# A change to a kernel

A Trainium2 kernel in raw Bass. Each change is traced through the code before it is run; then its result is given, and at the end why.

## The inputs

From the reference program:

~~~python
kernel_name = 'mk_xattn_ffn_d1_seqx_r8_72e220'
~~~

The reference program's inputs, by name, type and shape:

~~~text
x: float32 [64, 64, 128]
ctx_1024: float32 [64, 64, 128]
mask_BxS2_ff1: float32 [64, 64]
L0_xattn_wq: float32 [128, 128]
L0_xattn_wk: float32 [128, 128]
L0_xattn_wv: float32 [128, 128]
L0_xattn_ln_gamma: float32 [128]
L0_xattn_ln_beta: float32 [128]
L0_xattn_dense_w: float32 [128, 128]
L0_xattn_dense_b: float32 [128]
L0_ffn_ln1_g: float32 [128]
L0_ffn_ln1_b: float32 [128]
L0_ffn_ln2_g: float32 [128]
L0_ffn_ln2_b: float32 [128]
L0_ffn_Wq: float32 [128, 128]
L0_ffn_bq: float32 [128]
L0_ffn_Wk: float32 [128, 128]
L0_ffn_bk: float32 [128]
L0_ffn_Wv: float32 [128, 128]
L0_ffn_bv: float32 [128]
L0_ffn_Wp: float32 [128, 128]
L0_ffn_bp: float32 [128]
L0_ffn_gate_W: float32 [128, 8]
L0_ffn_gate_b: float32 [8]
L0_ffn_exp_W1: float32 [8, 128, 512]
L0_ffn_exp_b1: float32 [8, 512]
L0_ffn_exp_W2: float32 [8, 512, 128]
L0_ffn_exp_b2: float32 [8, 128]
~~~

## The kernel

This version passes the check below. Parts that the changes do not touch are left out, as marked.

~~~python
from contextlib import ExitStack
import concourse.bass as bass
from concourse import mybir
ALU = mybir.AluOpType
ACT = mybir.ActivationFunctionType
AX = mybir.AxisListType
F32 = mybir.dt.float32
F32R = mybir.dt.float32r
BF16 = mybir.dt.bfloat16
U32 = mybir.dt.uint32
I32 = mybir.dt.int32
P = 128
LANES = (0, 1)
EPS_X = 1e-5
EPS_K = 1e-6
EPS_A = 1e-6
MASKED = -1e30
def xattn_attention_moe(nc: bass.Bass, a, out):
    B, S, D = a["x"].shape
    HEADS = 16
    HD = D // HEADS
    TILES = B * S // P
    T = 4
    N = T * P
    GROUPS = TILES // T
    E, _, H = a["L0_ffn_exp_W1"].shape
    CH = H // P
    BPT = P // S
    HG = HEADS // 2
    UNITS = 2 * T
    SCALE = float(HD) ** -0.5
    TOKENS = B * S
    ROW = D + 2
    FIRST = 6
    BLOCKS = (2 * TOKENS + E * (P - 1)) // P
    SURE = -((E * (P - 1) - 2 * FIRST * N) // P)
    WHOLE = (2 * FIRST * N + E * (P - 1)) // P
    PART_BLOCKS = (SURE, BLOCKS - SURE)
    RESULTS_AT = WHOLE + 5
    LAST, PREV = GROUPS - 1, GROUPS - 2
    REGION = TOKENS + P
    SPARE = E * REGION
    RING = 8
    PAIRS = 2 * TOKENS
# ... lines 45 to 51 left out
    with ExitStack() as ctx:
        def sb(name, shape, dt=F32):
            return ctx.enter_context(nc.sbuf_tensor(name, shape, dt))
        def lanes(name, shape, dt=F32):
            return [sb(f"{name}{u}", shape, dt) for u in LANES]
        def sems(names):
            return [ctx.enter_context(nc.semaphore(n)) for n in names.split()]
        bank = [ctx.enter_context(nc.psum_tensor(f"bank{k}", [P, 512], F32)) for k in range(8)]
# ... lines 60 to 73 left out
        before = sb("before", [P, P], BF16)
# ... lines 75 to 228 left out
        def col(v):
            return v.rearrange("(p o) -> p o", o=1)
        def row(v):
            return v.rearrange("(o n) -> o n", o=1)
        def t4(ap):
            return ap.rearrange("p (t d) -> p t d", t=T)
        def over_d(ap):
            return ap.unsqueeze(2).broadcast_to([P, ap.shape[1], D])
        def over_t(ap):
            return ap.unsqueeze(1).broadcast_to([ap.shape[0], T, ap.shape[1]])
        def half(b):
            return slice(b * S, b * S + S)
# ... lines 241 to 259 left out
        ALL = range(GROUPS)
        AHEAD = 3
        sorted_dram = nc.dram_tensor("sorted_rows", (SPARE + GROUPS * P, ROW), F32, kind="Internal").ap()
        spare_v = sorted_dram[SPARE:SPARE + GROUPS * P, :].rearrange("(m p) c -> p m c", p=P)
        result_dram = nc.dram_tensor("result_rows", (PAIRS, D), F32, kind="Internal").ap()
# ... lines 265 to 267 left out
        def chunk(i):
            end = PART_BLOCKS[0] if i < PART_BLOCKS[0] else BLOCKS
            return min(i + RING, end) if (i - end + PART_BLOCKS[0 if i < PART_BLOCKS[0] else 1]) % RING == 0 else None
# ... lines 271 to 274 left out
        with nc.Block() as block:
            @block.sync
            def _(sp):
# ... lines 278 to 289 left out
                sp.wait_ge(blank_ok, 1)
                sp.dma_start(spare_v, blank[:, :].unsqueeze(1).broadcast_to([P, GROUPS, ROW])).then_inc(moe_loaded, 16)
                for e in range(E):
                    sp.dma_start(w2[:, e, :, :], w2_v[e]).then_inc(moe_loaded, 16)
                    sp.dma_start(b1[:, e, :], b1_v[:, e, :], allow_slow_non_contiguous=True).then_inc(moe_loaded, 16)
                sp.dma_start(b2[:, :, :].rearrange("p e d -> p (e d)"),
                             a["L0_ffn_exp_b2"].rearrange("e d -> (e d)").rearrange("(o n) -> o n", o=1)
                             .broadcast_to([P, E * D])).then_inc(moe_loaded, 16)
                for k in range(GROUPS - 2):
                    sp.wait_ge(cT_ps, k + 1)
# ... lines 300 to 308 left out
                def wait_part(p):
                    for u in LANES:
                        sp.wait_ge(scattered[u], (FIRST, GROUPS)[p] // 2 * 2 * T * 16)
                    if p == 1:
                        sp.wait_ge(blanked, E * 16)
# ... lines 314 to 323 left out
                def load_results(g):
                    for j in range(2):
                        sp.dma_start(first[2 * g + j], result_v[g][j]).then_inc(row_loaded[g], 16)
                for i in range(BLOCKS):
                    if i == 0:
                        wait_part(0)
                        sp.wait_ge(moe_loaded, (2 * E + 2) * 16)
                    if i == PART_BLOCKS[0]:
                        wait_part(1)
# ... lines 333 to 339 left out
                for s in range(RING):
                    sp.wait_ge(returned[s], ((BLOCKS - 1 - s) // RING + 1) * 16)
                for g in range(FIRST, GROUPS):
                    load_results(g)
                sp.wait_ge(stored, 16 * GROUPS)
            @block.tensor
            def _(pe):
# ... lines 347 to 472 left out
                def self_values(k):
                    pe.wait_ge(hT_ok, k + 1)
                    per_tile(F0, h1T[:, :, :].rearrange("p t n -> p (t n)"), wf[:, 2, :]).then_inc(vf_ps, 1)
                def scores(k, n):
                    u, bank_n = k % 2, score_bank[n % 2]
                    if k == 0 and n == 0:
                        pe.wait_ge(consts, 1)
                    if n < 2:
                        pe.wait_ge(qbd_ok, 2 * k + n + 1)
                    if n == 0:
                        pe.wait_ge(km0_ok, k + 1)
                    else:
                        pe.wait_ge(km_ok, k * (UNITS - 1) + n)
                    if k * UNITS + n >= 2:
                        pe.wait_ge(p_ok, k * UNITS + n - 1)
                    pe.matmul(bank_n[:, :], ident_bf[:, :], causal[:, :].unsqueeze(1).broadcast_to([P, HG, S]),
                              start=True, stop=False)
                    pe.matmul(bank_n[:, :], qbd[u][:, n % 2, n // 2, :], km[n % 2][:, :, :],
                              start=False, stop=True).then_inc(s_ps, 1)
                def subtract_max(k, n):
                    pe.wait_ge(mx_ok, k * UNITS + n + 1)
                    pe.matmul(score_bank[n % 2][:, :], neg_ident[:, :],
                              mx[:, n % 2, :].unsqueeze(2).broadcast_to([P, HG, S]),
                              start=False, stop=True, skip_group_check=True).then_inc(sm_ps, 1)
                def probs_T(k, n):
                    pe.wait_ge(p_ok, k * UNITS + n + 1)
                    if k * UNITS + n >= 1:
                        pe.wait_ge(pT_ok, k * UNITS + n)
                    for j in range(4):
                        last = pe.transpose(probT_bank[:, j * P:j * P + P], pr[:, n % 2, j * P:j * P + P], ident[:, :])
                    last.then_inc(pT_ps, 1)
                def probs_values(k, n):
                    u, t = k % 2, n // 2
                    pe.wait_ge(pT_ok, k * UNITS + n + 1)
                    if n == 0:
                        pe.wait_ge(vbd_ok, k + 1)
                    if n % 2 == 0 and k * T + t >= 1:
                        pe.wait_ge(y_ok, k * T + t)
                    W = 2 * BPT * (HD + 1)
                    for j in range(4):
                        hp = (n % 2) * 4 + j
                        last = pe.matmul(pv_bank[:, hp * W:hp * W + W].rearrange("p (b c) -> p b c", b=BPT),
                                         pT[:, j, :], vbd[u][:, t, :, hp, :], start=True, stop=True)
                    last.then_inc(pv_ps, 1)
                def y_T(k):
                    pe.wait_ge(y_ok, (k + 1) * T)
                    pe.wait_ge(xT_ok, min(k + AHEAD, GROUPS))
                    if k >= 1:
                        pe.wait_ge(rank_ok, k)
                    if k == FIRST:
                        pe.wait_ge(table, 1)
                    transposes(end_bank, y[k % 2]).then_inc(yT_ps, 1)
                def project_out(k):
                    pe.wait_ge(yT_ok, k + 1)
                    per_tile(end_bank, yT, wf[:, 3, :]).then_inc(f_ps, 1)
                def a_T(k):
                    pe.wait_ge(a_ok, k + 1)
                    transposes(end_bank, send[k % 2][:, :, 0, 0:D]).then_inc(aT2_ps, 1)
                def gate_logits(k):
                    pe.wait_ge(h2T_ok, k + 1)
                    lg = end_bank[:, 0:T * E].rearrange("p (t e) -> p t e", t=T)
                    pe.matmul(lg, ones_row[:, :], over_t(gb_row[:, :]), start=True, stop=True)
                    for t in range(T):
                        last = pe.matmul(lg[:, t, :], hgT[:, t, :], gate_w[:, :], start=False, stop=True,
                                         skip_group_check=True)
                    last.then_inc(lg_ps, 1)
                def ranks(k):
                    pe.wait_ge(picked_ok, k + 1)
                    pe.wait_ge(seen_ok, k + 1)
                    pe.wait_ge(lg_ok, k + 1)
                    rk = end_bank[:, 0:T * E].rearrange("p (t e) -> p t e", t=T)
                    pe.matmul(rk, before[:, :], picked[:, :, :], start=True, stop=True)
                    for n in range(1, T):
                        pe.matmul(rk[:, n:T, :], ones_bf[:, :], picked[:, 0:T - n, :], start=False, stop=True,
                                  skip_group_check=True)
                    pe.matmul(rk, ones_bf[:, :], over_t(seen_bf[:, :]), start=False, stop=True,
                              skip_group_check=True).then_inc(rank_ps, 1)
                def count_rows(p):
                    pe.wait_ge(seen_ok, (FIRST + 1, GROUPS + 1)[p])
                    pe.wait_ge(rank_ok, (FIRST, GROUPS)[p])
                    pe.matmul(end_bank[0:1, 0:E], ones_bf[:, 0:1], seen_bf[:, :], start=True, stop=True).then_inc(count_ps, 1)
                turned, hidden, result = bank[0], (bank[2], bank[4], bank[5], bank[6]), (bank[1], bank[3])
                def rows_T(i):
                    s = i % RING
                    pe.wait_ge(row_loaded[s], (i // RING + 1) * 16)
                    if i >= 1:
                        pe.wait_ge(rT_ok, i)
                    pe.transpose(turned[:, 0:P], rows[s][:, 0:D], ident[:, :]).then_inc(rT_ps, 1)
                def middle(i):
                    s = i % RING
                    pe.wait_ge(rT_ok, i + 1)
                    pe.wait_ge(w1_loaded[s % 4], (i // 4 + 1) * 16)
                    if i >= 2:
                        pe.wait_ge(mid_ok, CH * (i - 1))
                    for c in range(CH):
                        last = pe.matmul(hidden[2 * (s % 2) + c // 2][:, c % 2 * P:c % 2 * P + P],
                                         w1[s % 4][:, c * P:c * P + P], hT[s % 2][:, :], start=True, stop=True)
                        if c % 2:
                            last.then_inc(mid_ps, 1)
# ... lines 572 to 581 left out
                def blocks(low, high):
                    for i in range(low, high):
                        if i == PART_BLOCKS[0]:
                            pe.wait_ge(table_ok, 2)
                        if chunk(i):
                            held["experts"], held["at"] = table_part(mybir.EngineType.PE, expert_of, i, E - 1), i
                        if i + 1 < BLOCKS:
                            middle(i + 1)
                        if i + 2 < BLOCKS:
                            rows_T(i + 2)
                        output(i, held["experts"][i - held["at"]])
# ... lines 593 to 694 left out
                probs_T(PREV, 3)
                probs_values(PREV, 2)
                subtract_max(PREV, 4)
                a_T(PREV - 1)
                subtract_max(PREV, 5)
                probs_values(PREV, 3)
                probs_T(PREV, 4)
                gate_logits(PREV - 1)
                scores(PREV, 6)
                probs_T(PREV, 5)
                probs_values(PREV, 4)
                h_T(LAST)
                scores(PREV, 7)
                subtract_max(PREV, 6)
                self_keys(LAST)
                ranks(PREV - 1)
                self_queries(LAST)
                self_values(LAST)
                probs_values(PREV, 5)
                scores(LAST, 0)
                subtract_max(PREV, 7)
                probs_T(PREV, 6)
                count_rows(0)
                scores(LAST, 1)
                subtract_max(LAST, 0)
                probs_values(PREV, 6)
                probs_T(PREV, 7)
                probs_values(PREV, 7)
                probs_T(LAST, 0)
                scores(LAST, 2)
                subtract_max(LAST, 1)
                y_T(PREV)
                probs_T(LAST, 1)
                scores(LAST, 3)
                subtract_max(LAST, 2)
                probs_values(LAST, 0)
                project_out(PREV)
                probs_T(LAST, 2)
                scores(LAST, 4)
                subtract_max(LAST, 3)
                probs_values(LAST, 1)
                probs_T(LAST, 3)
                scores(LAST, 5)
                subtract_max(LAST, 4)
                probs_values(LAST, 2)
                probs_T(LAST, 4)
                scores(LAST, 6)
                subtract_max(LAST, 5)
                probs_values(LAST, 3)
                a_T(PREV)
                probs_T(LAST, 5)
                scores(LAST, 7)
                subtract_max(LAST, 6)
                probs_values(LAST, 4)
                gate_logits(PREV)
                probs_T(LAST, 6)
                subtract_max(LAST, 7)
                probs_values(LAST, 5)
                pe.wait_ge(table_ok, 1)
                pe.wait_ge(moe_loaded, (2 * E + 2) * 16)
                probs_T(LAST, 7)
                probs_values(LAST, 6)
                rows_T(0)
                ranks(PREV)
                probs_values(LAST, 7)
                middle(0)
                rows_T(1)
                blocks(0, 1)
                y_T(LAST)
                blocks(1, 3)
                project_out(LAST)
                blocks(3, 11)
                a_T(LAST)
                blocks(11, 13)
                gate_logits(LAST)
                blocks(13, 17)
                ranks(LAST)
                blocks(17, 20)
                count_rows(1)
                blocks(20, BLOCKS)
            @block.scalar
            def _(act):
                A = nc.scalar.activation
                F0, F1, F2 = front_bank
                def copy_cT(k):
                    act.wait_ge(cT_ps, k + 1)
                    if k >= 1:
                        act.wait_ge(k_ps, k)
                        act.wait_ge(v_ps, k)
                    nc.scalar.copy(cT[:, :], end_bank[:, :]).then_inc(cT_ok, 1)
                def copy_xT(k):
                    act.wait_ge(xT_ps, k + 1)
                    if k >= 1:
                        act.wait_ge(o_ps, k)
                    nc.scalar.copy(xnT[:, :], end_bank[:, :]).then_inc(xT_ok, 1)
                def x_normal(k):
                    u = k % 2
                    act.wait_ge(xoff_ok, k + 1)
# ... lines 793 to 823 left out
                def square_o(k):
# ... lines 825 to 827 left out
                    A(o_sq[:, :], F1[:, :], ACT.Square).then_inc(o2_ok, 1)
                def z_normal(k, tiles=range(T)):
                    u = k % 2
                    act.wait_ge(zoff_ok, k + 1)
                    if k >= 2:
                        act.wait_ge(xa_ok, k - 1)
                    for t in tiles:
                        last = A(zed[u][:, t, :], x1[u][:, t, :], ACT.Identity, bias=z_off[:, t:t + 1], scale=z_rs[:, t:t + 1])
                    if T - 1 in tiles:
                        last.then_inc(z_ok, 1)
# ... lines 838 to 849 left out
                def queries(k, g):
# ... lines 851 to 857 left out
                    last.then_inc(qbd_ok, 1)
                def exp_scores(k, n):
                    act.wait_ge(sm_ps, k * UNITS + n + 1)
                    if k * UNITS + n >= 2:
                        act.wait_ge(pT_ps, k * UNITS + n - 1)
                    A(pr[:, n % 2, :], score_bank[n % 2][:, :], ACT.Exp).then_inc(p_ok, 1)
                def copy_pT(k, n):
                    act.wait_ge(pT_ps, k * UNITS + n + 1)
                    if k * UNITS + n >= 1:
                        act.wait_ge(pv_ps, k * UNITS + n)
                    nc.scalar.copy(pT[:, :, :], probT_bank[:, :].rearrange("p (j q) -> p j q", j=4)).then_inc(pT_ok, 1)
                def copy_yT(k):
                    act.wait_ge(yT_ps, k + 1)
                    nc.scalar.copy(yT[:, :], end_bank[:, :]).then_inc(yT_ok, 1)
                def a_normal(k, tiles=range(T)):
                    u = k % 2
                    act.wait_ge(aoff_ok, k + 1)
                    if k >= 2:
                        act.wait_ge(scattered[u], k // 2 * 2 * T * 16)
                    for t in tiles:
                        last = A(send[u][:, t, 0, 0:D], xa[:, t, :], ACT.Identity, bias=e_off[:, t:t + 1], scale=e_rs[:, t:t + 1])
                    if T - 1 in tiles:
                        last.then_inc(a_ok, 1)
                def copy_h2T(k):
                    act.wait_ge(aT2_ps, k + 1)
                    A(hgT[:, :, :], t4(end_bank[:, :]), ACT.Identity, bias=cols[:, B2], scale=cols[:, G2])\
                        .then_inc(h2T_ok, 1)
                def second_copy(k):
                    act.wait_ge(a_ok, k + 1)
                    nc.scalar.copy(send[k % 2][:, :, 1, 0:D], send[k % 2][:, :, 0, 0:D]).then_inc(copied_ok, 1)
                def tanh_gap(k):
                    act.wait_ge(dl_ok, k + 1)
                    A(dlt[:, :], dlt[:, :], ACT.Tanh, scale=0.5).then_inc(e_ok, 1)
# ... lines 891 to 900 left out
                def blocks(low, high):
                    for i in range(low, high):
                        if i == 0:
                            act.wait_ge(table_ok, 1)
                            act.wait_ge(moe_loaded, (2 * E + 2) * 16)
                        if i == PART_BLOCKS[0]:
                            act.wait_ge(table_ok, 2)
                        if chunk(i):
                            held["experts"], held["at"] = table_part(mybir.EngineType.Activation, expert_of, i, E - 1), i
                        gelu(i, held["experts"][i - held["at"]])
                held = {}
                def beat(b):
# ... lines 913 to 962 left out
                    if b - 3 in ALL:
                        copy_pT(b - 3, 5)
                        exp_scores(b - 3, 6)
                    if b - 2 in ALL:
                        keys(b - 2, 0)
# ... lines 968 to 971 left out
                    if b - 2 in ALL:
                        queries(b - 2, 1)
                    if b - 1 in ALL:
                        square_v(b - 1)
                        copy_xT(b - 1)
                def load_results(g, j):
                    act.dma_start(first[2 * g + j], result_v[g][j]).then_inc(y_loaded[g // 3], 16)
                def store(g):
                    act.wait_ge(out_ok, g + 1)
                    act.dma_start(out_v[g], acc[:, g, :, :]).then_inc(stored, 16)
                for b in range(GROUPS + 2):
                    beat(b)
                exp_scores(PREV, 7)
                copy_pT(PREV, 6)
                exp_scores(LAST, 0)
                copy_pT(PREV, 7)
                copy_pT(LAST, 0)
                exp_scores(LAST, 1)
                z_normal(LAST, (0, 1))
                copy_yT(PREV)
                copy_pT(LAST, 1)
                exp_scores(LAST, 2)
                z_normal(LAST, (2, 3))
                copy_pT(LAST, 2)
                exp_scores(LAST, 3)
                copy_pT(LAST, 3)
                exp_scores(LAST, 4)
                a_normal(PREV, (0, 1))
                copy_pT(LAST, 4)
                a_normal(PREV, (2, 3))
                exp_scores(LAST, 5)
                copy_pT(LAST, 5)
                copy_h2T(PREV)
                exp_scores(LAST, 6)
                second_copy(PREV)
                copy_pT(LAST, 6)
                exp_scores(LAST, 7)
                A(ahead[:, :], ahead[:, :], ACT.Gelu)
                copy_pT(LAST, 7)
                tanh_gap(PREV)
                blocks(0, 2)
                copy_yT(LAST)
                blocks(2, 10)
                a_normal(LAST, (0, 1))
                blocks(10, 11)
                a_normal(LAST, (2, 3))
                blocks(11, 13)
                copy_h2T(LAST)
                blocks(13, 14)
                second_copy(LAST)
                blocks(14, 16)
                tanh_gap(LAST)
                blocks(16, RESULTS_AT)
                for s in range(RING):
                    act.wait_ge(returned[s], ((WHOLE - s) // RING + 1) * 16)
                load_results(0, 0)
                for n in range(1, 2 * FIRST):
                    load_results(n // 2, n % 2)
                    if RESULTS_AT + n - 1 < BLOCKS:
                        blocks(RESULTS_AT + n - 1, RESULTS_AT + n)
                for g in ALL:
                    store(g)
            @block.gpsimd
            def _(pool):
                G = nc.gpsimd
                steps = [0]
                def step(ins):
                    steps[0] += 1
                    ins.then_inc(setup, 1)
                    pool.wait_ge(setup, steps[0])
                def keep(ap, fill, compare, base, pattern, channel):
                    step(G.affine_select(out=ap, in_=ap, compare_op=compare, fill=fill, base=base,
                                         pattern=pattern, channel_multiplier=channel))
                def inv_sqrt(dst, src, n):
                    return G.tensor_tensor(dst, src, minus_half[:, 0:n], ALU.pow)
# ... lines 1047 to 1111 left out
                def scale_k(k):
                    pool.wait_ge(ssk_ok, k + 1)
                    inv_sqrt(rs[:, T:2 * T], ve[:, T:2 * T], T).then_inc(k_rstd, 1)
                def scale_q(k):
                    pool.wait_ge(ssq_ok, k + 1)
                    inv_sqrt(rs[:, 0:T], ve[:, 0:T], T).then_inc(q_rstd, 1)
# ... lines 1118 to 1136 left out
                def z_bias(k):
                    pool.wait_ge(z_ok, k + 1)
                    G.tensor_tensor(zed[k % 2][:, :, :], zed[k % 2][:, :, :], over_t(bp_b[:, :]), ALU.add).then_inc(zb_ok, 1)
# ... lines 1140 to 1148 left out
                def a_scale(k):
                    pool.wait_ge(a_var, k + 1)
                    inv_sqrt(e_rs[:, :], e_ve[:, :], T).then_inc(a_rstd, 1)
                def keep_residual(k):
                    pool.wait_ge(xa_ok, k + 1)
                    G.tensor_tensor(acc[:, k, :, :], x1[k % 2][:, :, :], xa[:, :, :], ALU.add).then_inc(res_ok, 1)
                def scatter(k, n):
                    u = k % 2
                    if n == 0:
                        pool.wait_ge(slot_ok, k + 1)
                        pool.wait_ge(copied_ok, k + 1)
                    j, t = n // T, n % T
                    G.indirect_dma_start(
                        out=sorted_dram, out_offset=bass.IndirectOffsetOnAxis(ap=slot_u[u][:, j, t:t + 1], axis=0),
                        in_=send[u][:, t, j, :], in_offset=None).then_inc(scattered[u], 16)
# ... lines 1164 to 1166 left out
                def blocks(low, high):
                    for i in range(low, high):
                        s = i % RING
                        pool.wait_ge(back_ok, i + 1)
                        G.indirect_dma_start(
                            out=result_dram, out_offset=bass.IndirectOffsetOnAxis(ap=rows[s][:, D:D + 1].bitcast(U32), axis=0),
                            in_=back[s % 4][:, :], in_offset=None, bounds_check=PAIRS - 1, oob_is_err=False).then_inc(returned[s], 16)
                def beat(b):
# ... lines 1175 to 1220 left out
                    if b - 4 in ALL:
                        scatter_two(b - 4, 3)
                for b in range(GROUPS + 1):
                    beat(b)
                head_keys(LAST, 1)
                z_bias(PREV)
                head_keys(LAST, 2)
                head_keys(LAST, 3)
                scatter_two(PREV - 1, 0)
                scatter(PREV - 1, 2)
                head_keys(LAST, 4)
                scatter(PREV - 1, 3)
                scatter(PREV - 1, 4)
                head_keys(LAST, 5)
                scatter(PREV - 1, 5)
                scatter(PREV - 1, 6)
                head_keys(LAST, 6)
                a_scale(PREV)
                head_keys(LAST, 7)
                keep_residual(PREV)
                scatter(PREV - 1, 7)
                z_bias(LAST)
                scatter(PREV, 0)
                blocks(0, 1)
                scatter(PREV, 1)
                blocks(1, 2)
                scatter(PREV, 2)
                blocks(2, 3)
                scatter(PREV, 3)
                blocks(3, 4)
                scatter(PREV, 4)
                blocks(4, 6)
                a_scale(LAST)
                blocks(6, 7)
                scatter(PREV, 5)
                blocks(7, 8)
                scatter(PREV, 6)
                blocks(8, 9)
                scatter(PREV, 7)
                blocks(9, 10)
                keep_residual(LAST)
                blocks(10, 19)
                for n in range(2 * T):
                    scatter(LAST, n)
                    blocks(19 + n, 20 + n)
                blocks(19 + 2 * T, BLOCKS)
            @block.vector
            def _(dve):
                V = nc.vector
                F0, F1, F2 = front_bank
                def moments(src, st, out):
                    for t in range(T):
                        V.bn_stats(st[:, t, :], src[:, t, :])
                    dve.drain()
                    for t in range(T):
                        last = V.bn_aggr(out[:, t, :], st[:, t, :])
                    return last
                def offset(dst, m, r):
                    return V.scalar_tensor_tensor(out=dst, in0=m, scalar=-1.0, in1=r, op0=ALU.mult, op1=ALU.mult)
                def x_moments(k):
                    u = k % 2
                    dve.wait_ge(x_loaded[u], (k // 2 + 1) * 16)
                    moments(x_sb[u], stats, mv)
                    dve.drain()
# ... lines 1285 to 1445 left out
                def self_values(k):
# ... lines 1447 to 1455 left out
                    last.then_inc(vbd_ok, 1)
                def score_max(k, n):
                    dve.wait_ge(s_ps, k * UNITS + n + 1)
                    if k * UNITS + n >= 2:
                        dve.wait_ge(sm_ps, k * UNITS + n - 1)
                    V.tensor_reduce(mx[:, n % 2, :], score_bank[n % 2][:, :].rearrange("p (h k) -> p h k", h=HG),
                                    AX.X, ALU.max).then_inc(mx_ok, 1)
                def attended(k, t):
                    u = k % 2
                    pv = pv_bank[:, 0:HG * 4 * (HD + 1)].rearrange("p (h b o c) -> p h b o c", h=HG, b=BPT, o=2)
                    dve.wait_ge(pv_ps, k * UNITS + 2 * t + 2)
                    if k >= 2:
                        dve.wait_ge(yT_ps, k - 1)
                    V.reciprocal(rden[:, :].rearrange("p (h o) -> p h o", o=2), pv[:, :, 0, :, HD])
                    dve.drain()
                    for b in range(BPT):
                        last = V.tensor_tensor(
                            y[u][half(b), t, :].rearrange("p (h o d) -> p h o d", h=HG, o=2), pv[half(b), :, b, :, 0:HD],
                            rden[half(b), :].rearrange("p (h o) -> p h o", o=2).unsqueeze(3)
                            .broadcast_to([S, HG, 2, HD]), ALU.mult)
                    last.then_inc(y_ok, 1)
                def add_residual(k):
                    dve.wait_ge(f_ps, k + 1)
                    dve.wait_ge(zb_ok, k + 1)
                    if k >= 1:
                        dve.wait_ge(res_ok, k)
                        dve.wait_ge(a_ok, k)
                    V.tensor_tensor(xa[:, :, :], t4(end_bank[:, :]), zed[k % 2][:, :, :], ALU.add).then_inc(xa_ok, 1)
                def a_moments(k):
                    a_stats(k)
                    a_variances(k)
                def a_stats(k):
                    dve.wait_ge(xa_ok, k + 1)
                    for t in range(T):
                        V.bn_stats(e_stats[:, t, :], xa[:, t, :])
                def a_variances(k):
                    dve.drain()
                    for t in range(T):
                        V.bn_aggr(e_mv[:, t, :], e_stats[:, t, :])
                    dve.drain()
                    V.tensor_scalar(e_ve[:, :], e_mv[:, :, 1], EPS_X, None, ALU.add).then_inc(a_var, 1)
                def a_offset(k):
                    dve.wait_ge(a_rstd, k + 1)
                    offset(e_off[:, :], e_mv[:, :, 0], e_rs[:, :]).then_inc(aoff_ok, 1)
                def copy_logits(k):
                    dve.wait_ge(lg_ps, k + 1)
                    V.tensor_copy(logits[:, :, :], end_bank[:, 0:T * E].rearrange("p (t e) -> p t e", t=T))\
                        .then_inc(lg_ok, 1)
                def top_two(k):
                    dve.wait_ge(lg_ok, k + 1)
                    for t in range(T):
                        V.max(top[:, t, :], logits[:, t, :])
                    dve.drain()
                    V.tensor_tensor(dlt[:, :], top[:, :, 1], top[:, :, 0], ALU.subtract).then_inc(dl_ok, 1)
                    for t in range(T):
                        last = V.max_index(topi[:, t, :], top[:, t, :], logits[:, t, :])
                    last.then_inc(topi_ok, 1)
                def gates(k):
                    u = k % 2
                    dve.wait_ge(topi_ok, k + 1)
                    V.tensor_copy(topf[:, :, :], topi[:, :, 0:2]).then_inc(gate_step, 1)
                    dve.wait_ge(gate_step, 2 * k + 1)
                    for j in range(2):
                        last = V.tensor_tensor(hot[:, j, :, :], iota8[:, :].unsqueeze(1).broadcast_to([P, T, E]),
                                               topf[:, :, j:j + 1].broadcast_to([P, T, E]), ALU.is_equal)
                    last.then_inc(gate_step, 1)
                    dve.wait_ge(gate_step, 2 * k + 2)
                    V.tensor_tensor(picked[:, :, :], hot[:, 0, :, :], hot[:, 1, :, :], ALU.add).then_inc(picked_ok, 1)
                    V.tensor_copy(send_i[u], row0[:, :, :])
                def weights(k):
                    u = k % 2
                    dve.wait_ge(e_ok, k + 1)
                    for j in range(2):
                        V.tensor_scalar(send_w[u][:, :, j], dlt[:, :], (-0.5, 0.5)[j], 0.5, ALU.mult, ALU.add)
                def slots(k):
                    u = k % 2
                    dve.wait_ge(rank_ps, k + 1)
                    V.tensor_tensor(rank[:, :, :], end_bank[:, 0:T * E].rearrange("p (t e) -> p t e", t=T),
                                    over_t(region[:, :]), ALU.add).then_inc(rank_ok, 1)
                    V.tensor_reduce(added[:, :], picked[:, :, :].rearrange("p t e -> p e t"), AX.X, ALU.add).then_inc(slot_step, 1)
                    V.tensor_scalar(row0[:, :, :], row0[:, :, :], float(N), None, ALU.add)
                    dve.wait_ge(rank_ok, k + 1)
                    V.tensor_tensor(hot[:, :, :, :].rearrange("p j t e -> p j (t e)"),
                                    hot[:, :, :, :].rearrange("p j t e -> p j (t e)"),
                                    rank[:, :, :].rearrange("p t e -> p (t e)").unsqueeze(1).broadcast_to([P, 2, T * E]),
                                    ALU.mult).then_inc(slot_step, 1)
                    dve.wait_ge(slot_step, 4 * k + 2)
                    V.tensor_tensor(seen[:, :], seen[:, :], added[:, :], ALU.add).then_inc(slot_step, 1)
                    V.tensor_reduce(slot_f[:, :, :].rearrange("p j t -> p (j t)"),
                                    hot[:, :, :, :].rearrange("p j t e -> p (j t) e"), AX.X, ALU.add).then_inc(slot_step, 1)
                    dve.wait_ge(slot_step, 4 * k + 4)
                    V.tensor_copy(slot_u[u][:, :, :], slot_f[:, :, :]).then_inc(slot_ok, 1)
                    V.tensor_copy(seen_bf[:, :], seen[:, :]).then_inc(seen_ok, 1)
                def take_counts(p):
                    dve.wait_ge(count_ps, p + 1)
                    V.tensor_copy(counts[:, :], end_bank[0:1, 0:E]).then_inc(table, 1)
                def tails():
                    dve.drain()
                    V.tensor_tensor(tail_of[:, :], counts[:, :], region[0:1, :], ALU.add).then_inc(tails_ok, 1)
# ... lines 1555 to 1560 left out
                def begun_blocks(p):
                    blocks_in((begun, n_blocks)[p], 0, ALU.is_gt)
                def whole_blocks():
                    blocks_in(whole, 1, ALU.is_ge)
                def add_up(lengths, n):
# ... lines 1566 to 1569 left out
                    dve.drain()
                def pass_ends(n, m):
                    V.tensor_tensor(past[:, 0:n, 0:m], block_i[:, 0:n].unsqueeze(2).broadcast_to([1, n, m]),
                                    last_block[:, 0:m].unsqueeze(1).broadcast_to([1, n, m]), ALU.is_ge)
                    dve.drain()
                def count_passed(n, m):
                    V.tensor_tensor(jumped[:, 0:n, 0:m], past[:, 0:n, 0:m], jump[:, 0:m].unsqueeze(1).broadcast_to([1, n, m]),
                                    ALU.mult)
                    V.tensor_reduce(block_e[:, 0:n], past[:, 0:n, 0:m], AX.X, ALU.add)
                    dve.drain()
                def add_jumps(n, m):
                    V.tensor_reduce(block_r[:, 0:n], jumped[:, 0:n, 0:m], AX.X, ALU.add)
                def whole_ends():
                    dve.drain()
                    V.tensor_scalar(jump[:, 0:E], whole[:, :], -float(P), float(REGION), ALU.mult, ALU.add)
                    add_up(whole[:, :], E)
                def first_table():
                    add_jumps(SURE, E)
                    V.tensor_scalar(expert_of[:, 0:SURE], block_e[:, 0:SURE], float(E - 1), None, ALU.min)
                    dve.drain()
                    V.scalar_tensor_tensor(out=row_of[:, 0:SURE], in0=block_i[:, 0:SURE], scalar=float(P),
                                           in1=block_r[:, 0:SURE], op0=ALU.mult, op1=ALU.add).then_inc(table_ok, 1)
                def segments():
                    dve.drain()
                    V.memset(taken[:, 0:1], 0.0)
                    V.tensor_scalar(taken[:, 1:E + 1], last_block[:, 0:E], float(SURE), None, ALU.min)
                    V.memset(start_row[:, 2 * E:2 * E + 1], float(SPARE))
                    V.scalar_tensor_tensor(out=start_row[:, E:2 * E], in0=begun[:, :], scalar=float(P), in1=region[0:1, :],
                                           op0=ALU.mult, op1=ALU.add)
                    dve.drain()
                    V.tensor_tensor(whole[:, :], taken[:, 1:E + 1], taken[:, 0:E], ALU.subtract)
                    dve.drain()
                    V.scalar_tensor_tensor(out=start_row[:, 0:E], in0=whole[:, :], scalar=float(P), in1=region[0:1, :],
                                           op0=ALU.mult, op1=ALU.add)
                    V.tensor_tensor(length[:, 0:E], begun[:, :], whole[:, :], ALU.subtract)
                    dve.drain()
                    V.tensor_tensor(apart[:, :], start_row[:, 1:2 * E + 1], start_row[:, 0:2 * E], ALU.subtract)
                def second_lengths():
                    dve.drain()
                    V.tensor_tensor(length[:, E:2 * E], n_blocks[:, :], begun[:, :], ALU.subtract)
                    dve.drain()
                    V.scalar_tensor_tensor(out=jump[:, :], in0=length[:, :], scalar=-float(P), in1=apart[:, :],
                                           op0=ALU.mult, op1=ALU.add)
                    add_up(length[:, :], 2 * E)
                def second_table():
                    n = BLOCKS - SURE
                    add_jumps(n, 2 * E)
                    dve.drain()
                    V.tensor_scalar(second[:, 0:n], block_e[:, 0:n], float(E), -float(E), ALU.is_ge, ALU.mult)
                    dve.drain()
                    V.scalar_tensor_tensor(out=expert_of[:, SURE:BLOCKS], in0=block_e[:, 0:n], scalar=float(2 * E - 1),
                                           in1=second[:, 0:n], op0=ALU.min, op1=ALU.add)
                    V.tensor_scalar(block_r[:, 0:n], block_r[:, 0:n], start_row[:, 0:1], None, ALU.add)
                    dve.drain()
                    V.scalar_tensor_tensor(out=row_of[:, SURE:BLOCKS], in0=block_i[:, 0:n], scalar=float(P),
                                           in1=block_r[:, 0:n], op0=ALU.mult, op1=ALU.add).then_inc(table_ok, 1)
                turned, result = bank[0], (bank[1], bank[3])
                def turn(i):
                    dve.wait_ge(rT_ps, i + 1)
                    if i >= 2:
                        dve.wait_ge(mid_ps, 2 * i - 2)
                    V.tensor_scalar(hT[i % 2][:, :], turned[:, 0:P], cols[:, G2], cols[:, B2], ALU.mult, ALU.add)\
                        .then_inc(rT_ok, 1)
# ... lines 1633 to 1642 left out
                def add_results(g):
                    if g < FIRST:
                        dve.wait_ge(y_loaded[g // 3], 32 * 3)
                    else:
                        dve.wait_ge(row_loaded[g], ((BLOCKS - 1 - g) // RING + 1) * 16 + 32)
                    dve.wait_ge(res_ok, g + 1)
                    V.tensor_tensor(acc[:, g, :, :], acc[:, g, :, :], first[2 * g], ALU.add)
                    dve.drain()
                    V.tensor_tensor(acc[:, g, :, :], acc[:, g, :, :], first[2 * g + 1], ALU.add).then_inc(out_ok, 1)
                def blocks(low, high):
                    for i in range(low, high):
                        if chunk(i):
                            held["experts"], held["at"] = table_part(mybir.EngineType.DVE, expert_of, i, E - 1), i
                        if i + 2 < BLOCKS:
                            turn(i + 2)
                        weigh(i, held["experts"][i - held["at"]])
                        if i >= BLOCKS - 3:
                            add_results(i - BLOCKS + 3)
                held = {}
                def beat(b):
# ... lines 1663 to 1735 left out
                    if b - 3 in ALL:
                        score_max(b - 3, 7)
                    if b - 4 in ALL:
                        slots(b - 4)
                    if b - 2 in ALL:
                        unit0_keys(b - 2)
                V.memset(seen[:, :], 0.0)
                V.memset(seen_bf[:, :], 0.0).then_inc(seen_ok, 1)
                V.memset(ones_r[:, :].bitcast(F32), 1.0)
                V.memset(ahead[:, :], 0.0)
                V.memset(kvz[:, :, :, :, :], 0.0).then_inc(zeroed, 1)
                for b in range(GROUPS + 2):
                    beat(b)
                self_values(LAST)
                attended(PREV, 2)
                z_offset(LAST)
                score_max(LAST, 0)
                score_max(LAST, 1)
                take_counts(0)
                attended(PREV, 3)
                score_max(LAST, 2)
                whole_blocks()
                score_max(LAST, 3)
                whole_ends()
                add_residual(PREV)
                attended(LAST, 0)
                score_max(LAST, 4)
                a_stats(PREV)
                a_variances(PREV)
                score_max(LAST, 5)
                pass_ends(SURE, E)
                a_offset(PREV)
                attended(LAST, 1)
                score_max(LAST, 6)
                count_passed(SURE, E)
                first_table()
                score_max(LAST, 7)
                copy_logits(PREV)
                top_two(PREV)
                attended(LAST, 2)
                gates(PREV)
                dve.wait_ge(moe_loaded, (2 * E + 2) * 16)
                turn(0)
                weights(PREV)
                slots(PREV)
                attended(LAST, 3)
                turn(1)
                blocks(0, 4)
                add_residual(LAST)
                blocks(4, 5)
                a_stats(LAST)
                blocks(5, 6)
                a_variances(LAST)
                blocks(6, 8)
                a_offset(LAST)
                blocks(8, 10)
                begun_blocks(0)
                blocks(10, 11)
                segments()
                blocks(11, 14)
                copy_logits(LAST)
                top_two(LAST)
                blocks(14, 15)
                gates(LAST)
                blocks(15, 17)
                weights(LAST)
                blocks(17, 18)
                slots(LAST)
                blocks(18, 21)
                take_counts(1)
                tails()
                blocks(21, 22)
                begun_blocks(1)
                blocks(22, 23)
                second_lengths()
                blocks(23, 24)
                pass_ends(BLOCKS - SURE, 2 * E)
                blocks(24, 25)
                count_passed(BLOCKS - SURE, 2 * E)
                blocks(25, 26)
                second_table()
                blocks(26, BLOCKS)
                for g in range(3, GROUPS):
                    add_results(g)
_INS = ['x', 'ctx_1024', 'mask_BxS2_ff1', 'L0_xattn_wq', 'L0_xattn_wk', 'L0_xattn_wv', 'L0_xattn_ln_gamma',
        'L0_xattn_ln_beta', 'L0_xattn_dense_w', 'L0_xattn_dense_b', 'L0_ffn_ln1_g', 'L0_ffn_ln1_b', 'L0_ffn_ln2_g',
        'L0_ffn_ln2_b', 'L0_ffn_Wq', 'L0_ffn_bq', 'L0_ffn_Wk', 'L0_ffn_bk', 'L0_ffn_Wv', 'L0_ffn_bv', 'L0_ffn_Wp',
        'L0_ffn_bp', 'L0_ffn_gate_W', 'L0_ffn_gate_b', 'L0_ffn_exp_W1', 'L0_ffn_exp_b1', 'L0_ffn_exp_W2',
        'L0_ffn_exp_b2']
def kernel(**inputs):
    import numpy as _np
    import concourse.bacc as _bacc
    from concourse import mybir as _mybir
    from concourse.bass_utils import run_bass_kernel_spmd as _run
    nc = _bacc.Bacc("TRN2", target_bir_lowering=False, num_devices=1)
    arrays, args = {}, {}
    for name in _INS:
        arr = _np.ascontiguousarray(inputs[name])
        arrays[f"in_{name}_dram"] = arr
        args[name] = nc.dram_tensor(f"in_{name}_dram", arr.shape, _mybir.dt.from_np(arr.dtype), kind="ExternalInput").ap()
    out = nc.dram_tensor("out_0_dram", (64, 64, 128), _mybir.dt.float32, kind="ExternalOutput").ap()
# ... lines 1837 to 1840 left out
~~~

## The check

Each version is built for the chip and then run in the instruction-level simulator with its race detector on. The run must end, and the outputs must be finite and agree with the reference within bounds. A version can fail by a data race, a semaphore race, a deadlock, NaN or inf, wrong values, a read of memory that it has not written, or a refusal by the build. The simulator fills memory that was never written with NaN and refuses most reads of bytes that still belong to an earlier tile.

## Change 1, to the kernel above

~~~diff
--- before.py
+++ after.py
@@ -721,57 +721,60 @@
                 probs_T(PREV, 7)
                 probs_values(PREV, 7)
                 probs_T(LAST, 0)
+                subtract_max(LAST, 1)
                 scores(LAST, 2)
-                subtract_max(LAST, 1)
                 y_T(PREV)
                 probs_T(LAST, 1)
+                probs_values(LAST, 0)
+                subtract_max(LAST, 2)
                 scores(LAST, 3)
-                subtract_max(LAST, 2)
-                probs_values(LAST, 0)
                 project_out(PREV)
                 probs_T(LAST, 2)
+                probs_values(LAST, 1)
+                subtract_max(LAST, 3)
                 scores(LAST, 4)
-                subtract_max(LAST, 3)
-                probs_values(LAST, 1)
                 probs_T(LAST, 3)
+                probs_values(LAST, 2)
+                subtract_max(LAST, 4)
                 scores(LAST, 5)
-                subtract_max(LAST, 4)
-                probs_values(LAST, 2)
                 probs_T(LAST, 4)
+                probs_values(LAST, 3)
+                subtract_max(LAST, 5)
                 scores(LAST, 6)
-                subtract_max(LAST, 5)
-                probs_values(LAST, 3)
+                probs_T(LAST, 5)
+                probs_values(LAST, 4)
+                subtract_max(LAST, 6)
+                scores(LAST, 7)
                 a_T(PREV)
-                probs_T(LAST, 5)
-                scores(LAST, 7)
-                subtract_max(LAST, 6)
-                probs_values(LAST, 4)
-                gate_logits(PREV)
                 probs_T(LAST, 6)
+                probs_values(LAST, 5)
                 subtract_max(LAST, 7)
-                probs_values(LAST, 5)
                 pe.wait_ge(table_ok, 1)
                 pe.wait_ge(moe_loaded, (2 * E + 2) * 16)
+                rows_T(0)
                 probs_T(LAST, 7)
                 probs_values(LAST, 6)
-                rows_T(0)
-                ranks(PREV)
+                rows_T(1)
+                gate_logits(PREV)
                 probs_values(LAST, 7)
                 middle(0)
-                rows_T(1)
                 blocks(0, 1)
+                pe.wait_ge(y_ok, GROUPS * T)
+                blocks(1, 2)
+                ranks(PREV)
+                blocks(2, 3)
                 y_T(LAST)
-                blocks(1, 3)
+                blocks(3, 5)
                 project_out(LAST)
-                blocks(3, 11)
+                blocks(5, 13)
                 a_T(LAST)
-                blocks(11, 13)
+                blocks(13, 15)
                 gate_logits(LAST)
-                blocks(13, 17)
+                blocks(15, 18)
                 ranks(LAST)
-                blocks(17, 20)
+                blocks(18, 21)
                 count_rows(1)
-                blocks(20, BLOCKS)
+                blocks(21, BLOCKS)
             @block.scalar
             def _(act):
                 A = nc.scalar.activation
@@ -987,41 +990,42 @@
                 copy_pT(PREV, 7)
                 copy_pT(LAST, 0)
                 exp_scores(LAST, 1)
-                z_normal(LAST, (0, 1))
                 copy_yT(PREV)
                 copy_pT(LAST, 1)
                 exp_scores(LAST, 2)
-                z_normal(LAST, (2, 3))
+                z_normal(LAST, (0, 1))
                 copy_pT(LAST, 2)
                 exp_scores(LAST, 3)
+                z_normal(LAST, (2, 3))
                 copy_pT(LAST, 3)
                 exp_scores(LAST, 4)
+                copy_pT(LAST, 4)
+                exp_scores(LAST, 5)
                 a_normal(PREV, (0, 1))
-                copy_pT(LAST, 4)
                 a_normal(PREV, (2, 3))
-                exp_scores(LAST, 5)
                 copy_pT(LAST, 5)
-                copy_h2T(PREV)
                 exp_scores(LAST, 6)
-                second_copy(PREV)
                 copy_pT(LAST, 6)
                 exp_scores(LAST, 7)
+                copy_h2T(PREV)
                 A(ahead[:, :], ahead[:, :], ACT.Gelu)
                 copy_pT(LAST, 7)
+                second_copy(PREV)
+                blocks(0, 3)
                 tanh_gap(PREV)
-                blocks(0, 2)
+                blocks(3, 4)
                 copy_yT(LAST)
-                blocks(2, 10)
+                blocks(4, 12)
                 a_normal(LAST, (0, 1))
-                blocks(10, 11)
+                blocks(12, 13)
                 a_normal(LAST, (2, 3))
-                blocks(11, 13)
+                blocks(13, 15)
                 copy_h2T(LAST)
-                blocks(13, 14)
+                blocks(15, 16)
                 second_copy(LAST)
-                blocks(14, 16)
+                blocks(16, 18)
                 tanh_gap(LAST)
-                blocks(16, RESULTS_AT)
+                blocks(18, RESULTS_AT)
                 for s in range(RING):
                     act.wait_ge(returned[s], ((WHOLE - s) // RING + 1) * 16)
                 load_results(0, 0)
@@ -1240,30 +1244,31 @@
                 keep_residual(PREV)
                 scatter(PREV - 1, 7)
                 z_bias(LAST)
+                blocks(0, 3)
                 scatter(PREV, 0)
-                blocks(0, 1)
+                blocks(3, 4)
                 scatter(PREV, 1)
-                blocks(1, 2)
+                blocks(4, 5)
                 scatter(PREV, 2)
-                blocks(2, 3)
+                blocks(5, 6)
                 scatter(PREV, 3)
-                blocks(3, 4)
+                blocks(6, 7)
                 scatter(PREV, 4)
-                blocks(4, 6)
+                blocks(7, 8)
                 a_scale(LAST)
-                blocks(6, 7)
+                blocks(8, 9)
                 scatter(PREV, 5)
-                blocks(7, 8)
-                scatter(PREV, 6)
-                blocks(8, 9)
-                scatter(PREV, 7)
                 blocks(9, 10)
                 keep_residual(LAST)
-                blocks(10, 19)
+                blocks(10, 11)
+                scatter(PREV, 6)
+                blocks(11, 12)
+                scatter(PREV, 7)
+                blocks(12, 21)
                 for n in range(2 * T):
                     scatter(LAST, n)
-                    blocks(19 + n, 20 + n)
-                blocks(19 + 2 * T, BLOCKS)
+                    blocks(21 + n, 22 + n)
+                blocks(21 + 2 * T, BLOCKS)
             @block.vector
             def _(dve):
                 V = nc.vector
@@ -1757,64 +1762,64 @@
                 whole_blocks()
                 score_max(LAST, 3)
                 whole_ends()
+                pass_ends(SURE, E)
+                score_max(LAST, 4)
+                attended(LAST, 0)
                 add_residual(PREV)
-                attended(LAST, 0)
-                score_max(LAST, 4)
+                count_passed(SURE, E)
+                score_max(LAST, 5)
                 a_stats(PREV)
                 a_variances(PREV)
-                score_max(LAST, 5)
-                pass_ends(SURE, E)
+                first_table()
+                score_max(LAST, 6)
+                attended(LAST, 1)
                 a_offset(PREV)
-                attended(LAST, 1)
-                score_max(LAST, 6)
-                count_passed(SURE, E)
-                first_table()
                 score_max(LAST, 7)
+                dve.wait_ge(moe_loaded, (2 * E + 2) * 16)
+                turn(0)
+                attended(LAST, 2)
+                turn(1)
+                attended(LAST, 3)
+                blocks(0, 1)
                 copy_logits(PREV)
                 top_two(PREV)
-                attended(LAST, 2)
                 gates(PREV)
-                dve.wait_ge(moe_loaded, (2 * E + 2) * 16)
-                turn(0)
+                blocks(1, 3)
+                slots(PREV)
                 weights(PREV)
-                slots(PREV)
-                attended(LAST, 3)
-                turn(1)
-                blocks(0, 4)
+                blocks(3, 6)
                 add_residual(LAST)
-                blocks(4, 5)
+                blocks(6, 7)
                 a_stats(LAST)
-                blocks(5, 6)
+                blocks(7, 8)
                 a_variances(LAST)
-                blocks(6, 8)
+                blocks(8, 10)
                 a_offset(LAST)
-                blocks(8, 10)
+                blocks(10, 12)
                 begun_blocks(0)
-                blocks(10, 11)
+                blocks(12, 13)
                 segments()
-                blocks(11, 14)
+                blocks(13, 16)
                 copy_logits(LAST)
                 top_two(LAST)
-                blocks(14, 15)
                 gates(LAST)
-                blocks(15, 17)
+                blocks(16, 19)
+                slots(LAST)
                 weights(LAST)
-                blocks(17, 18)
-                slots(LAST)
-                blocks(18, 21)
+                blocks(19, 22)
                 take_counts(1)
                 tails()
-                blocks(21, 22)
+                blocks(22, 23)
                 begun_blocks(1)
-                blocks(22, 23)
+                blocks(23, 24)
                 second_lengths()
-                blocks(23, 24)
+                blocks(24, 25)
                 pass_ends(BLOCKS - SURE, 2 * E)
-                blocks(24, 25)
+                blocks(25, 26)
                 count_passed(BLOCKS - SURE, 2 * E)
-                blocks(25, 26)
+                blocks(26, 27)
                 second_table()
-                blocks(26, BLOCKS)
+                blocks(27, BLOCKS)
                 for g in range(3, GROUPS):
                     add_results(g)
 _INS = ['x', 'ctx_1024', 'mask_BxS2_ff1', 'L0_xattn_wq', 'L0_xattn_wk', 'L0_xattn_wv', 'L0_xattn_ln_gamma',
~~~

### Trace

1. The diff in order.
- PE: `subtract_max`/`scores`/`probs_values` of LAST are reordered (`score_bank`, `pv_bank`). `rows_T(0)` and `rows_T(1)` come earlier (`turned` = bank[0]). `gate_logits(PREV)` and `ranks(PREV)` come later (`end_bank`). A bare `y_ok` wait is added, and the block ranges shift.
- ACT: `z_normal`, `a_normal`, `copy_h2T`, `second_copy` and `tanh_gap` move, and the block ranges shift.
- Pool: `blocks(0, 3)` goes before `scatter(PREV, 0)`. The other scatters of PREV are respaced, and LAST's start at block 21.
- DVE: the table steps, `add_residual(PREV)`, `turn(0)` and `turn(1)` move. `copy_logits`, `top_two` and `gates` of PREV follow `blocks(0, 1)`. For both PREV and LAST, `slots` now precedes `weights`.

2. Sizes. The output shape gives 4096 tokens with D = 128, so TILES is 32, GROUPS 8, LAST 7 and PREV 6. The shape of `L0_ffn_exp_W1` gives E = 8. SURE is -((1016 - 6144)//128) = 41. BLOCKS is 9208//128 = 71, WHOLE is 55 and RESULTS_AT is 60. Every shifted constant up to 29 lies below 41. Pool's ranges are 0-3, 3-4, ..., 12-21, 21-29, 29-71, with no gap. PE's 0-1, 1-2, 2-3, 3-5, 5-13, 13-15, 15-18, 18-21, 21-71 are complete. ACT and DVE ranges also join.

3. Does the score reorder lose a guard? `scores(LAST, 2)` waits `p_ok` for 7*8+2-1 = 57, which is `exp_scores(LAST, 0)` done, and it writes `score_bank[0]`. `subtract_max(LAST, 1)` works on `score_bank[1]` after `mx_ok` 58. In the middle, `scores(LAST, 5)` waits `p_ok` 60, meaning exp of unit 3. The last, `scores(LAST, 7)`, waits 62, meaning exp of unit 5. The guards are inside the functions and hold in the new order. `probs_values(n)` still waits `pT_ok` for its own unit.

4. Does `end_bank` stay serial? The chain is `y_T(PREV)`, `yT_ok`, `project_out(PREV)`, `xa_ok`, `a_T(PREV)` through `a_ok`, `h2T_ok`, `gate_logits(PREV)`, `lg_ok`, `ranks(PREV)`, then `y_T(LAST)` waiting `rank_ok` 7. Each writer waits for the previous reader, so the moves do not break it.

5. Can the early block work reuse a live bank? `result[1]` is bank[3], first written by `output(1)`. Before the change `y_T(LAST)` supplied a wait on `y_ok` 32 ahead of `blocks(1, 3)`; now `pe.wait_ge(y_ok, GROUPS * T)` supplies it. `rows_T(0)` into bank[0] now precedes the `p_ok` 64 wait of `probs_T(LAST, 7)`. If bank[0] were `score_bank[1]`, this would meet `exp_scores(LAST, 7)`. The bank assignment is in the left-out lines 60 to 73, so this stays undecided and carries no weight.

6. Is there a cycle?
- DVE `turn(0)` needs `rT_ps` 1 from `rows_T(0)`, which needs `table_ok` 1. `first_table` is earlier on DVE, so this clears.
- PE `rows_T(1)` needs `rT_ok` 1 from `turn(0)`, and DVE's preceding `score_max(LAST, 7)` has its scores already issued.
- `attended(LAST, 2)` needs `pv_ps` 62, that is unit 5, issued before `rows_T(0)`.
- PE `blocks(0, 1)` calls `rows_T(2)`, needing `turn(1)`, which follows only `attended(LAST, 2)`.
- DVE `attended(LAST, 3)` needs unit 7's values, issued before `middle(0)`.
- DVE `blocks(0, 1)` runs `turn(2)`, which waits `mid_ps` 2, supplied by `middle(0)`.
- PE `ranks(PREV)` needs `picked_ok` 7 from `gates(PREV)`, which sits after DVE `blocks(0, 1)`. PE's `blocks(1, 2)` calls `rows_T(3)`, needing `rT_ok` 3 from that same `turn(2)`.
- DVE `blocks(1, 3)` needs `rows_T(4)` and `output(2)`, both before `y_T(LAST)` on PE.
- `slots(PREV)` then takes `rank_ps` 7 and releases `y_T(LAST)`.
No printed wait closes a loop. The body of `output` is left out.

7. `add_residual(PREV)` now follows `attended(LAST, 0)`, which needs `pv_ps` 58. That count comes from `probs_values(LAST, 1)`, which follows `project_out(PREV)` on PE; `project_out` needs only `yT_ok`. ACT's `a_normal(PREV)` waits `aoff_ok` 7, whose DVE source needs work already on PE. This part proceeds.

8. What does `scatter(PREV, 0)` wait for? It waits `slot_ok` 7 and `copied_ok` 7, then its DMA reads `in_=send[u][:, t, j, :]`, a whole row. ROW is `D + 2`: D values plus two extra columns. `a_normal` and `second_copy` fill only `0:D`. The remaining two are named by `send_i[u]` in `gates` and `send_w[u]` in `weights`. Their definitions are in left-out lines, but the row is scattered whole, and no other printed line carries the gate weight to the expert rows.

9. Who orders `weights` ahead of that read? `weights(k)` waits `e_ok` and writes `send_w[u][:, :, j]`, and it has no `then_inc`. Before the change `weights(PREV)` stood ahead of `slots(PREV)`, whose later `.then_inc(slot_ok, 1)` followed it on DVE. Now DVE runs `slots(PREV)`, raising `slot_ok` to 7, and only then `weights(PREV)`. The handshake that covered the weight column is gone from that position.

10. Could another wait cover it for PREV? Pool first runs `blocks(0, 3)`, waiting `back_ok` 3, which belongs to blocks 0 to 2. On DVE those blocks end before `slots(PREV)`, so they precede `weights(PREV)` too. `copied_ok` 7 comes from ACT's `second_copy(PREV)`, issued before ACT's `blocks(0, 3)`, while `tanh_gap(PREV)` comes after them. `scatter(PREV, 1)` follows `back_ok` 4, block 3, which DVE weighs after `weights(PREV)`, but scatter 0 has no such cover. With u = 0, n = 0, the DMA reads `send[0][:, 0, 0, :]` while DVE writes `send_w[0][:, :, 0]`, and nothing printed orders the pair.

11. Does LAST share this? `scatter(LAST, 0)` follows Pool's `blocks(12, 21)`, waiting `back_ok` 21. Block 20 lies in DVE's `blocks(19, 22)`, after `weights(LAST)`. If `weigh` raises `back_ok`, that pair is ordered; the increment is not printed.

12. Weighing. The counts hold, and no deadlock is visible. The unordered write of `send_w[0]` against the read by `scatter(PREV, 0)` exists on every schedule, because no wait covers it. Stale weights would also give wrong values, but the race detector should report the access pair first. The forecast is a data race on `send[0]`, resting on `send_w` being a view of `send`.

Verdict before the run: it fails with a data race (chance of passing: 6 in 100).

### Result

The version failed with a data race.

~~~text
RaceCondition: Single-core race (core 0)
READ(send0) without proper synchronization with prior op WRITE(send0) which is DVE instruction #945, but this READ is only synchronized with DVE instructions through #943. The current op is SDMA packets on SWDGE queue 0 (qPoolDynamic) engines 0,1,2,3,4,5,6,7,8,9,10,11,12,13,14,15 (#51 on engine 0).
Prior Instruction I-13496 : DVE TensorScalarPtr wait:S[e_ok]>=7 out=[dt.float32@send0_set+129:[[1040, 128], [260, 4]]] in=[dt.float32@dlt_set:[[4, 128], [1, 4]], -0.5, 0.5] op0=AluOpType.mult reverse0=False op1=AluOpType.add reverse1=False apply_transpose=False is_tensor_scalar_addr=False is_scalar_tensor_tensor=False is_tensor_tensor_scan=False negate_second_output=False 
Current Instruction I-11404 :  PL DMACopy out=[dt.float32@sorted_rows_set:[[130, 34816], [1, 130]]] in=[dt.float32@send0_set:[[1040, 128], [1, 130]], dt.uint32@slot_u0_set:[[8, 128], [1, 1]], R[Pool_last_index_11402]] queue=qPoolDynamic mode=Copy oob_is_err=True cce_op=AluOpType.bypass single_packet=False ant_dge_precooked=False  update:S[scattered0]+=16
~~~

## Trying a fix

Steps 9 and 10 found this: DVE #945, writing `send0` from element 129, is the second write of `weights(PREV)`; the scatter is synchronized only through #943. `weights` must precede `slot_ok` again. LAST's identical swap, likely covered by `back_ok`, is mended too.

~~~diff
--- before.py
+++ after.py
@@ -1786,6 +1786,6 @@
                 gates(PREV)
                 blocks(1, 3)
+                weights(PREV)
                 slots(PREV)
-                weights(PREV)
                 blocks(3, 6)
                 add_residual(LAST)
@@ -1805,6 +1805,6 @@
                 gates(LAST)
                 blocks(16, 19)
+                weights(LAST)
                 slots(LAST)
-                weights(LAST)
                 blocks(19, 22)
                 take_counts(1)
~~~

`slot_ok` again follows both weight writes on DVE, so every scatter is ordered after them. The new risk is a cycle: `slots(PREV)` now stands behind `e_ok` 7. ACT raises it after `blocks(0, 3)`, whose hidden blocks PE issues before `y_T(LAST)`, and `dl_ok` 7 comes from the earlier `top_two(PREV)`. LAST has the same shape. A race in the later shifted blocks, hidden so far, remains possible. Chance of passing: 88 in 100.

The patched version passed the check.

The pass confirms that restoring `weights` before `slots` removes the race and brings no deadlock in the simulator; the patched version was not run on a chip. It cures the fault, giving up the change's placing of `slots` ahead of the `e_ok` wait. The try's "second write" is false: the factor -0.5 marks j = 0, the first. Whether LAST's hunk was needed stays open, since the increment of `back_ok` is not printed and no run tested that hunk alone.

## Why change 1 failed

The rule comes from code and message: a write without `then_inc` is published to another engine, or to a DMA that another engine issues, by an increment on a later compute instruction or a drain of its engine, not by an increment on an earlier instruction. Before the change, `slot_ok` near the end of `slots(PREV)` protected the weight column. The Trainium skill's overview calls the engines independent processors, ordered only through semaphores, so on a chip the DMA could send an old weight; not run.

The trace in hindsight. The forecast was right, by the real cause. Steps 8 to 10 decided it and hold. The message settles step 8's doubt about `send_w`, since the write lands inside `send0`. Steps 5 and 6 rested on left-out lines (bank assignment, `output`); the patched version passing, with those moves kept, settles them for the simulator. Step 11's cover for LAST leaned on the unprinted increment of `back_ok`; no run shows that order alone, because the patch reversed it as well.

To carry over. When a producer without its own increment is moved past the instruction whose semaphore publishes it, list every consumer of those bytes, on that engine and outside it, and check that each is still ordered after the producer, directly or through other waits or an explicit drain. Include DMAs that read the whole row.
